# A change to a kernel

A Trainium2 kernel in Tile for eight cores. Each change is traced through the code before it is run; then its result is given, and at the end why.

## The inputs

From the reference program:

~~~python
kernel_name = 'mk_macaron_d1_jaxref_r8_3406a5'
~~~

The reference program's inputs, by name, type and shape, before any split over the cores:

~~~text
L0_attn_x: bfloat16 [4, 512, 128]
L0_attn_Wq: bfloat16 [128, 1024]
L0_attn_Wk: bfloat16 [128, 1024]
L0_attn_Wv: bfloat16 [128, 1024]
L0_attn_Wo: bfloat16 [1024, 128]
L0_ffn_router_w: bfloat16 [128, 8]
L0_ffn_w1: bfloat16 [8, 128, 128]
L0_ffn_w2: bfloat16 [8, 128, 128]
L0_ffn_shared_gate_up: bfloat16 [128, 256]
L0_ffn_shared_down: bfloat16 [128, 128]
L0_ffn_shared_gate_w: bfloat16 [128, 1]
~~~

## The kernel

This version passes the check below.

~~~python
from contextlib import contextmanager
import concourse.bass as bass
import concourse.tile as tile
from concourse import mybir
from concourse.masks import make_identity
F32 = mybir.dt.float32
BF = mybir.dt.bfloat16
H = mybir.dt.float16
ALU = mybir.AluOpType
ACT = mybir.ActivationFunctionType
AX = mybir.AxisListType
BIG = 1.0e30
ORDER = """
pA.0.@ST pQ.0.@m eA.0.#0 pA.2.@ST eQ.0.#1 pA.6.@o pV.0.1.@ST eA.6.#0 eA.2.#1 S.0.1.@S S.1.0.@S eV.0.1.#0 pQ.2.@m red.0.1 pB.0.@ST pV.2.0.@o
red.1.0 eB.0.#0 pQ.6.@ST eV.2.0.#0 S.0.2.@S eQ.6.#0 S.0.0.@S red.0.2 pB.1.@ST pV.3.0.@o eB.1.#0 red.0.0 pB.2.@ST eV.3.0.#0 S.1.3.@S eB.2.#0
S.1.1.@S red.1.3 pB.4.@ST eQ.2.#0 red.1.1 S.0.3.@S eB.4.#0 pQ.4.@ST red.0.3 pB.6.@ST eQ.4.#0 S.1.2.@S mmax.0 S.2.1.@S eB.6.#0 maxes.0
red.1.2 pA.4.@ST gneg.0.#1 pV.2.1.@o dd.0 eA.4.#0 pV.1.1.@m red.2.1 S.2.3.@S eV.1.1.#0 mmax.1 S.3.2.@S red.2.3 gtr.0.@m pV.1.0.@ST red.3.2
gev.0.#0 S.5.3.@S eV.1.0.#0 qk.0.1.@ST maxes.1 red.5.3 S.2.2.@S eV.2.1.#0 gneg.1.#1 dd.1 pV.3.1.@m red.2.2 S.3.3.@S eV.3.1.#0 bias.0.1
red.3.3 S.2.0.@S pexp.0.1 qk.0.0.@ST red.2.0 S.3.0.@S bias.0.0 red.3.0 S.5.2.@S pexp.0.0 pV.0.0.@m maxes.2 red.5.2 gneg.2.#1 S.3.1.@S dd.2
alpha.0 gtr.1.@ST eV.0.0.#0 red.3.1 gtr.2.@o S.4.3.@S gev.1.#0 qk.1.0.@ST red.4.3 S.5.0.@S bias.1.0 qk.1.1.@ST red.5.0 pexp.1.0 S.5.1.@S
bias.1.1 maxes.3 red.5.1 S.4.0.@S gneg.3.#1 dd.3 pexp.1.1 rsum.0.0.@m.h1 red.4.0 S.4.2.@S qk.2.1.@ST red.4.2 gev.2.#0 S.4.1.@S alpha.2
alpha.3 gtr.3.@o red.4.1 S.6.0.@S gev.3.#0 bias.2.1 alpha.1 maxes.5 qk.2.0.@ST red.6.0 gneg.5.#1 pexp.2.1 S.6.3.@S dd.5 bias.2.0 maxes.4
red.6.3 S.7.2.@S gneg.4.#1 pexp.2.0 dd.4 gtr.5.@o rsum.0.1 red.7.2 S.6.1.@S qk.3.0.@ST lscan.0 red.6.1 S.7.0.@S lnl.0 gev.5.#0 bias.3.0
esub.0.#1 red.7.0 gtr.4.@o pexp.3.0 qk.4.0.@ST gev.4.#1 S.6.2.@S S.7.3.@S wscan.0 bias.4.0 red.6.2 alpha.5 alpha.4 qk.4.1.@ST wexp.0
pexp.4.0 bias.4.1 wbc.0.#0 red.7.3 S.7.1.@S rsum.2.0.@o.h0 red.7.1 pexp.4.1 rsum.2.1 wtr.0.@m lscan.2 qk.3.1.@ST wmul.0.0.#1 bias.3.1 lnl.2
qk.5.0.@ST esub.2.#1 pexp.3.1 bias.5.0 rsum.4.0.@o.h1 maxes.6 wmul.0.1.#1 wscan.2 rsum.4.1 maxes.7 gneg.6.#1 rsum.3.0.@m.h1 wexp.2 dd.6
pexp.5.0 lscan.4 rsum.1.0.@ST.h0 wbc.2.#1 rsum.1.1 gneg.7.#1 rsum.3.1 dd.7 lscan.1 wtr.2.@o lscan.3 alpha.6 lnl.1 gtr.6.@ST wmul.2.0.#0
lnl.3 gtr.7.@m esub.1.#1 gev.6.#0 qk.5.1.@ST lnl.4 bias.5.1 wscan.1 alpha.7 wmul.2.1.#0 wexp.1 qk.6.1.@ST pexp.5.1 bias.6.1 wbc.1.#0
gev.7.#1 pv.2.@o esub.4.#0 esub.3.#0 wscan.4 wscan.3 pexp.6.1 wtr.1.@m oev.2.#1 qk.7.0.@ST wmul.1.0.#0 bias.7.0 wexp.3 wexp.4 qk.6.0.@ST
pexp.7.0 wbc.4.#0 bias.6.0 wmul.1.1.#0 rsum.5.0.@o.h1 wbc.3.#0 rsum.5.1 wtr.4.@m pexp.6.0 lscan.5 qk.7.1.@ST wmul.4.0.#1 bias.7.1 lnl.5
wtr.3.@o pexp.7.1 esub.5.#1 rsum.6.0.@ST.h0 rsum.6.1 wscan.5 wmul.4.1.#1 wmul.3.0.#0 pv.1.@m wexp.5 wbc.5.#0 lscan.6 wmul.3.1.#0
rsum.7.0.@ST.h0 oev.1.#0 rsum.7.1 lnl.6 pv.4.@m esub.6.#0 lscan.7 wscan.6 lnl.7 wexp.6 wtr.5.@o esub.7.#0 oev.4.#0 wbc.6.#0 wscan.7 pv.3.@ST
wmul.5.0.#1 wexp.7 wbc.7.#0 wtr.6.@m oev.3.#0 pv.0.@ST wmul.5.1.#1 wmul.6.0.#1 wtr.7.@o oev.0.#0 pv.5.@ST wmul.7.0 wo.0.0.@S wo.0.1.@S
oev.5.#0 wo.4.0 wo.2.0 wo.3.0 wo.4.1 wo.1.1 wmul.6.1.#1 wo.1.0 wmul.7.1 pv.6.@m pv7.0.@ST oev.6.#1 pv7.1.@ST oev7.0.#0 wo.5.0 wo.6.0
oev7.1.#0 wo.7.0 wo.6.1 wo.2.1 wo.3.1 wo.5.1 wo.7.1
"""
def input_shard_spec():
    return {"L0_attn_x": (("core_a", "core_b"), None, None)}
def kernel(tc, ins, outs):
    nc = tc.nc
    out = outs[0]
    x_d = ins["L0_attn_x"]
    with (
        tc.tile_pool(name="const", bufs=1) as cp,
        tc.tile_pool(name="work", bufs=2) as wp,
        tc.tile_pool(name="psum", bufs=1, space=bass.MemoryType.PSUM) as pp,
    ):
        pid = nc.partition_id()
        half = pid & 1
        partner = (pid & 6) + (1 - half)
        x_sb = cp.tile([128, 4, 128], BF, name="x_sb")
        nc.sync.dma_start(out=x_sb[:], in_=x_d[0].rearrange("(p t) d -> p t d", p=128))
        rw = cp.tile([128, 9], BF, name="rw")
        nc.scalar.dma_start(out=rw[:, 0:8], in_=ins["L0_ffn_router_w"][:, :])
        nc.scalar.dma_start(out=rw[:, 8:9], in_=ins["L0_ffn_shared_gate_w"][:, :])
        w1 = cp.tile([128, 8, 128], BF, name="w1")
        nc.sync.dma_start(out=w1[:], in_=ins["L0_ffn_w1"].rearrange("e d f -> d e f"))
        sgu = cp.tile([128, 256], BF, name="sgu")
        nc.sync.dma_start(out=sgu[:], in_=ins["L0_ffn_shared_gate_up"][:, :])
        w2 = cp.tile([128, 8, 128], BF, name="w2")
        nc.sync.dma_start(out=w2[:], in_=ins["L0_ffn_w2"].rearrange("e f d -> f e d"))
        sd = cp.tile([128, 128], BF, name="sd")
        nc.sync.dma_start(out=sd[:], in_=ins["L0_ffn_shared_down"][:, :])
        wq = cp.tile([128, 1024], BF, name="wq")
        nc.sync.dma_start(out=wq[:], in_=ins["L0_attn_Wq"][:, :])
        wk = cp.tile([128, 1024], BF, name="wk")
        nc.sync.dma_start(out=wk[:], in_=ins["L0_attn_Wk"][:, :])
        wv = cp.tile([128, 1024], BF, name="wv")
        nc.sync.dma_start(out=wv[:], in_=ins["L0_attn_Wv"][:, :])
        wo = cp.tile([128, 8, 128], BF, name="wo")
        nc.sync.dma_start(out=wo[:], in_=ins["L0_attn_Wo"].rearrange("(p r) n -> r p n", r=128))
        nc.scalar.preload_act_table_set("sqrt_and_others")
        ident = cp.tile([128, 128], H, name="ident")
        make_identity(nc, ident[:])
        ind8 = cp.tile([128, 8], H, name="ind8")
        ind8f = cp.tile([128, 8], F32, name="ind8f")
        nc.vector.tensor_reduce(out=ind8f[:], in_=ident[:].rearrange("p (j i) -> p j i", i=16), axis=AX.X, op=ALU.add)
        nc.vector.tensor_copy(ind8[:], ind8f[:])
        indP = cp.tile([128, 8, 16], H, name="indP")
        nc.gpsimd.memset(indP[:], 0.0)
        for r0 in (0, 64):
            nc.gpsimd.tensor_copy(indP[r0:r0 + 8], ident[r0:r0 + 8, r0:r0 + 8].unsqueeze(2).to_broadcast([8, 8, 16]))
        NG = 32
        rst = cp.tile([128, NG], F32, name="rst")
        nc.vector.memset(rst[:], 0.0)
        nc.vector.memset(rst[:].rearrange("p (a j) -> p a j", j=8)[:, :, 0:1], -BIG)
        gna = cp.tile([128, 8, 2, 2, 64], H, name="gna")
        nc.gpsimd.memset(gna[:].bitcast(F32), 0.0)
        dda = cp.tile([128, 8, 2, 4, 8], F32, name="dda")
        nc.gpsimd.memset(dda[:, :, 0], -BIG)
        nc.gpsimd.memset(dda[:, :, 1], 0.0)
        gns = [gna[:, k] for k in range(8)]
        dds = [dda[:, k] for k in range(8)]
        msk = cp.tile([128, NG], F32, name="msk")
        nc.gpsimd.memset(msk[:], 1.0)
        nc.gpsimd.memset(msk[:].rearrange("p (a j) -> p a j", j=8)[:, :, 7:8], 0.0)
        last = {}
        region = [0, False]
        placed = {}
        def after(a, b):
            if region[1] and placed.get(id(b)) == region[0]:
                return
            tc.add_manual_dep(a.ins, b.ins.name, mybir.DependencyInfo(mybir.DependencyClass.NoSync, mybir.DependencyReason.DATA), reason="order")
        def place(i):
            placed[id(i)] = region[0] if region[1] else -1
            return i
        @contextmanager
        def in_order():
            region[0] += 1
            with tc.manual_schedule():
                region[1] = True
                yield
                region[1] = False
        def load_set(name):
            i = place(nc.scalar.preload_act_table_set(name))
            if "act" in last:
                after(i, last["act"])
            last["set"] = i
        def act(*a, **k):
            i = place(nc.scalar.activation(*a, **k))
            if "set" in last:
                after(i, last["set"])
            last["act"] = i
            return i
        def layernorm(xin, nm, produce=None):
            st = [wp.tile([128, 6], F32, name=f"st_{nm}", bufs=6) for _ in range(2)]
            mv = [wp.tile([128, 2], F32, name=f"mv_{nm}", bufs=6) for _ in range(2)]
            sd_ = [wp.tile([128, 1], F32, name=f"sd_{nm}", bufs=6) for _ in range(2)]
            rs = [wp.tile([128, 1], F32, name=f"rs_{nm}", bufs=6) for _ in range(2)]
            xn = [wp.tile([128, 128], H, name=f"xn_{nm}", bufs=6) for _ in range(2)]
            xc = [wp.tile([128, 128], F32, name=f"xc_{nm}", bufs=6) for _ in range(2)]
            for t in range(2):
                if produce is not None:
                    produce(t)
                nc.vector.bn_stats(out=st[t][:], in_=xin[t])
                nc.vector.bn_aggr(out=mv[t][:], in_=st[t][:])
                act(sd_[t][:], mv[t][:, 1:2], ACT.Sqrt, bias=eps[:, 0:1])
            for t in range(2):
                nc.vector.tensor_scalar(out=xc[t][:], in0=xin[t], scalar1=mv[t][:, 0:1], scalar2=None, op0=ALU.subtract)
            for t in range(2):
                nc.vector.reciprocal(rs[t][:], sd_[t][:])
                nc.vector.tensor_scalar(out=xn[t][:], in0=xc[t][:], scalar1=rs[t][:], scalar2=None, op0=ALU.mult)
            load_set("silu_and_others" if nm != "b" else "natural_log_exp_and_others")
            xnT = wp.tile([128, 256], H, name=f"xnT_{nm}")
            ps = [pp.tile([128, 128], H, name=f"tp_{nm}", tag=tag) for tag in "mo"]
            for t in range(2):
                tr = nc.tensor.transpose(ps[t][:], xn[t][:], ident[:])
            if nm == "a":
                warmers(1, 512, "S", tr)
            for t in range(2):
                nc.vector.tensor_copy(xnT[:, t * 128:(t + 1) * 128], ps[t][:])
            return xnT
        def ffn(xnT, xin, xout, nm):
            mm = nc.tensor.matmul
            lgp = pp.tile([128, 2, 9], F32, name=f"lg_{nm}", tag="m")
            for t in range(2):
                mm(lgp[:, t, :], lhsT=xnT[:, t * 128:(t + 1) * 128], rhs=rw[:], start=True, stop=True)
            hs = [pp.tile([128, 256], F32, name=f"hs_{nm}", tag="S", bufs=2) for _ in range(2)]
            for k in range(2):
                mm(hs[k][:], lhsT=sgu[:, k * 128:(k + 1) * 128], rhs=xnT[:], start=True, stop=True)
            hh = {0: pp.tile([128, 2, 256], F32, name=f"h0_{nm}", tag="o")[:]}
            h26 = pp.tile([128, 4, 256], F32, name=f"h2_{nm}", tag="ST", bufs=2)
            hh[2], hh[6] = h26[:, 0:2], h26[:, 2:4]
            hh[4] = pp.tile([128, 2, 256], F32, name=f"h4_{nm}", tag="ST", bufs=2)[:]
            for e in (0, 2, 6, 4):
                for k in range(2):
                    mm(hh[e][:, k, :], lhsT=w1[:, e + k, :], rhs=xnT[:], start=True, stop=True)
            ss = wp.tile([128, 8, 256], H, name=f"ss_{nm}")
            sg = wp.tile([128, 256], H, name=f"sg_{nm}")
            act(sg[:], hs[0][:], ACT.Silu)
            m8 = wp.tile([128, 2, 8], F32, name=f"m8_{nm}")
            for t in range(2):
                nc.vector.max(out=m8[:, t, :], in_=lgp[:, t, 0:8])
            ex = wp.tile([128, 2, 10], F32, name=f"ex_{nm}")
            nc.vector.tensor_copy(ex[:, :, 8:9], lgp[:, :, 8:9])
            nc.vector.tensor_tensor(out=ex[:, :, 9:10], in0=m8[:, :, 1:2], in1=m8[:, :, 0:1], op=ALU.subtract)
            nc.vector.tensor_tensor(out=ex[:, :, 0:8], in0=lgp[:, :, 0:8], in1=m8[:, :, 0:1].to_broadcast([128, 2, 8]), op=ALU.subtract)
            th = wp.tile([128, 2, 10], F32, name=f"th_{nm}")
            act(th[:], ex[:], ACT.Tanh, scale=0.5)
            tk = wp.tile([128, 2, 2, 8], F32, name=f"tk_{nm}")
            nc.vector.tensor_tensor(out=tk[:], in0=lgp[:, :, 0:8].unsqueeze(2).to_broadcast([128, 2, 2, 8]), in1=m8[:, :, 0:2].unsqueeze(3).to_broadcast([128, 2, 2, 8]), op=ALU.is_ge)
            sg2 = wp.tile([128, 2, 8], F32, name=f"sg2_{nm}")
            nc.vector.scalar_tensor_tensor(out=sg2[:], in0=tk[:, :, 0], scalar=-2.0, in1=tk[:, :, 1], op0=ALU.mult, op1=ALU.add)
            sw = wp.tile([128, 2, 1], F32, name=f"sw_{nm}")
            nc.vector.tensor_scalar(out=sw[:], in0=th[:, :, 8:9], scalar1=0.25, scalar2=0.25, op0=ALU.mult, op1=ALU.add)
            cw = wp.tile([128, 2, 8], H, name=f"cw_{nm}")
            for t in range(2):
                nc.vector.scalar_tensor_tensor(out=cw[:, t, :], in0=sg2[:, t, :], scalar=th[:, t, 9:10], in1=tk[:, t, 1], op0=ALU.mult, op1=ALU.add)
            pl = nc.gpsimd
            dn = wp.tile([128, 2, 10], F32, name=f"dn_{nm}")
            pl.tensor_scalar(out=dn[:], in0=th[:], scalar1=-1.0, scalar2=1.0, op0=ALU.mult, op1=ALU.add)
            up1 = wp.tile([128, 2, 8], F32, name=f"up1_{nm}")
            pl.tensor_scalar(out=up1[:], in0=th[:, :, 0:8], scalar1=2.0, scalar2=2.0, op0=ALU.mult, op1=ALU.add)
            rd = wp.tile([128, 2, 8], F32, name=f"rd_{nm}")
            act(ss[:, 0:2], hh[0], ACT.Silu)
            act(ss[:, 2:4], hh[2], ACT.Silu)
            su = wp.tile([128, 1, 256], H, name=f"su_{nm}")
            hcs = {8: su}
            nc.vector.tensor_tensor(out=su[:, 0], in0=sg[:], in1=hs[1][:], op=ALU.mult)
            nc.vector.reciprocal(rd[:], dn[:, :, 0:8])
            pl.tensor_tensor(out=up1[:], in0=up1[:], in1=rd[:], op=ALU.mult)
            for w in (4, 2, 1):
                pl.tensor_tensor(out=up1[:, :, 0:w], in0=up1[:, :, 0:w], in1=up1[:, :, w:2 * w], op=ALU.add)
            den = wp.tile([128, 2, 1], F32, name=f"den_{nm}")
            pl.tensor_tensor(out=den[:], in0=up1[:, :, 0:1], in1=dn[:, :, 9:10], op=ALU.mult)
            act(ss[:, 4:6], hh[4], ACT.Silu)
            act(ss[:, 6:8], hh[6], ACT.Silu)
            if nm == "a":
                load_set("sqrt_and_others")
            def bcast(e, n, cb):
                for k in range(n):
                    for t in range(2):
                        nc.tensor.transpose(cb[:, k, t * 128:(t + 1) * 128], cw[:, t, e + k:e + k + 1].to_broadcast([128, 128]), ident[:])
            def weigh(e, n, cb, s):
                hcs[e] = wp.tile([128, n, 256], H, name=f"hc_{nm}", bufs=5)
                nc.vector.tensor_tensor(out=hcs[e][:], in0=s, in1=cb, op=ALU.mult)
            def down(e, n, acc):
                for k in range(n):
                    for t in range(2):
                        w = w2[:, e + k, :] if e < 8 else sd[:]
                        last["down"] = mm(acc[:, t, :], lhsT=hcs[e][:, k, t * 128:(t + 1) * 128], rhs=w, start=(e + k in (0, 8) and t == 0), stop=(e + k in (7, 8)), skip_group_check=True)
            def cbt(tag, bufs):
                return pp.tile([128, 2, 256], H, name=f"cb_{nm}", tag=tag, bufs=bufs)
            cb0 = cbt("m", 1)
            bcast(0, 2, cb0)
            cb1 = cbt("S", 2)
            bcast(2, 2, cb1)
            weigh(0, 2, cb0[:], ss[:, 0:2])
            cb2 = cbt("S", 2)
            bcast(4, 2, cb2)
            weigh(2, 2, cb1[:], ss[:, 2:4])
            cb3 = cbt("m", 1)
            bcast(6, 2, cb3)
            y = pp.tile([128, 2, 128], F32, name=f"y_{nm}", tag="o")
            down(0, 2, y)
            weigh(4, 2, cb2[:], ss[:, 4:6])
            down(2, 2, y)
            ys = pp.tile([128, 2, 128], F32, name=f"ys_{nm}", tag="ST", bufs=2)
            down(8, 1, ys)
            down(4, 2, y)
            weigh(6, 2, cb3[:], ss[:, 6:8])
            rec = wp.tile([128, 2], F32, name=f"rec_{nm}")
            nc.vector.reciprocal(rec[:], den[:, :, 0])
            down(6, 2, y)
            tmp = wp.tile([128, 2, 128], F32, name=f"tmp_{nm}")
            for t in range(2):
                nc.vector.scalar_tensor_tensor(out=tmp[:, t, :], in0=ys[:, t, :], scalar=sw[:, t, :], in1=xin[:, t, :], op0=ALU.mult, op1=ALU.add)
            def finish(t):
                nc.vector.scalar_tensor_tensor(out=xout[:, t, :], in0=y[:, t, :], scalar=rec[:, t:t + 1], in1=tmp[:, t, :], op0=ALU.mult, op1=ALU.add)
            return finish
        eps = cp.tile([128, 1], F32, name="eps")
        nc.vector.memset(eps[:], 1e-5)
        idx = cp.tile([128, 4], H, name="idx")
        warm = cp.tile([128, 512], H, name="warm")
        nc.vector.memset(warm[:].bitcast(F32), 0.0)
        nc.vector.tensor_copy(idx[:, 0:1], warm[:, bass.ds(half, 1)])
        def warmers(n, w, tag, dep):
            for _ in range(n):
                wps = pp.tile([128, 512], F32, name="wps", tag=tag, bufs=2)
                w_i = nc.tensor.matmul(wps[:, 0:w], lhsT=warm[:, 0:128], rhs=warm[:, 0:w], start=True, stop=True)
                if dep is not None:
                    after(w_i, dep)
        wps = pp.tile([128, 512], F32, name="wps", tag="S", bufs=2)
        nc.tensor.matmul(wps[:, 0:256], lhsT=warm[:, 0:128], rhs=warm[:, bass.ds(half * 256, 256)], start=True, stop=True)
        warmers(4, 512, "S", None)
        warmers(1, 256, "S", None)
        xo = x_sb[:, bass.ds(half * 2, 2), :]
        xnT = layernorm([xo[:, t, :] for t in range(2)], "a")
        x1 = cp.tile([128, 2, 128], F32, name="x1")
        with in_order():
            finish1 = ffn(xnT, xo, x1, "a")
        warmers(6, 256, "S", last["down"])
        x2T = layernorm([x1[:, t, :] for t in range(2)], "b", finish1)
        x1p = cp.tile([128, 2, 2, 128], BF, name="x1p")
        nc.gpsimd.tensor_copy(x1p[:, 0], x1[:])
        nc.gpsimd.tensor_tensor(out=x1p[:, 1], in0=x1[:], in1=x1p[:, 0], op=ALU.subtract)
        xall = cp.tile([128, 8, 256], H, name="xall")
        with tc.collective(replica_groups=[list(range(8))], shared_outs=[xall[:]], sems=1) as cc:
            (recv,) = cc.sems
            inc = cc.remote_dma_broadcast_einops(xall[:], x2T[:], remote_sem=recv, repeat="R p f -> S p R f")
            cc.wait_inc(recv, inc, acquire=[xall[:]])
        QT = cp.tile([128, 8, 256], H, name="QT")
        KT = cp.tile([128, 8, 512], H, name="KT")
        V = cp.tile([128, 4, 16, 64], H, name="V")
        oT = cp.tile([128, 8, 256], H, name="oT")
        vec, sca, pool = nc.vector, nc.scalar, nc.gpsimd
        SPLIT = 2
        ts = {}
        BUFS = {"S": 2, "ST": 2, "m": 1, "o": 1}
        GROUP = {0: 1, 1: 1, 2: 2, 4: 2, 6: 2}
        def ptile(key, shape, dt, tag):
            if tag == "ST":
                big = pp.tile([128, 1024 if dt == F32 else 2048], dt, name="st", tag="ST", bufs=2)
                n = 1
                for d in shape[1:]:
                    n *= d
                t = big[:, 0:n]
                ts["big", key] = big
                if len(shape) == 3:
                    t = t.rearrange("p (a b) -> p a b", a=shape[1])
                elif len(shape) == 4:
                    t = t.rearrange("p (a b c) -> p a b c", a=shape[1], b=shape[2])
            else:
                t = pp.tile(shape, dt, name=f"ps_{tag}", tag=tag, bufs=BUFS[tag])[:]
            ts[key] = t
            return t
        def wtile(key, shape, dt, bufs=8):
            ts[key] = wp.tile(shape, dt, name=f"w_{key[0]}", bufs=bufs)
            return ts[key]
        def evac(out, in_, alt, scale=None):
            if alt:
                if scale is None:
                    vec.tensor_copy(out, in_)
                else:
                    vec.tensor_scalar(out=out, in0=in_, scalar1=scale, scalar2=None, op0=ALU.mult)
            elif scale is None:
                sca.copy(out, in_)
            else:
                sca.activation(out, in_, ACT.Copy, scale=scale)
        theirs = xall[:].rearrange("p r f -> p (r f)")
        def proj2(out, w, p, n, rhs):
            for i in range(n):
                nc.tensor.matmul(out[:, i, :], lhsT=w[:, (p + i) * 128:(p + i + 1) * 128], rhs=rhs, start=True, stop=True)
        def o_pA(p, _, tag, alt, heat):
            proj2(ptile(("A", p), [128, 2, 256], F32, tag), wk, p, 2, x2T[:])
        def o_eA(p, _, tag, alt, heat):
            evac(KT[:, p:p + 2, 0:256], ts["A", p], alt)
        def o_pB(p, _, tag, alt, heat):
            proj2(ptile(("B", p), [128, GROUP[p], 256], F32, tag), wk, p, GROUP[p], theirs[:, bass.ds(partner * 256, 256)])
        def o_eB(p, _, tag, alt, heat):
            evac(KT[:, p:p + GROUP[p], 256:512], ts["B", p], alt)
        def o_pQ(p, _, tag, alt, heat):
            proj2(ptile(("Q", p), [128, 2, 256], F32, tag), wq, p, 2, x2T[:])
        def o_eQ(p, _, tag, alt, heat):
            evac(QT[:, p:p + 2, :], ts["Q", p], alt, 0.125)
        def o_pV(kt, a, tag, alt, heat):
            v = ptile(("V", kt, a), [128, 512], F32, tag)
            lhsT = x2T[:, kt * 128:(kt + 1) * 128] if kt < 2 else theirs[:, bass.ds(partner * 256 + (kt - 2) * 128, 128)]
            nc.tensor.matmul(v, lhsT=lhsT, rhs=wv[:, a * 512:(a + 1) * 512], start=True, stop=True)
        def o_eV(kt, a, tag, alt, heat):
            evac(V[:, kt, 8 * a:8 * a + 8, :].rearrange("p h d -> p (h d)"), ts["V", kt, a], alt)
        def o_S(p, k, tag, alt, heat):
            qt, par = divmod(k, 2)
            rows = slice(par * 64, par * 64 + 64)
            s = ptile(("S", p, k), [128, 512], F32, tag)
            if p < SPLIT:
                for q in range(2):
                    nc.tensor.matmul(s[:, q * 256:(q + 1) * 256], lhsT=QT[rows, p, q * 128:(q + 1) * 128], rhs=KT[rows, p, qt * 256:(qt + 1) * 256], start=True, stop=True)
            else:
                nc.tensor.matmul(s, lhsT=QT[rows, p, qt * 128:(qt + 1) * 128], rhs=KT[rows, p, :], start=True, stop=True)
        def o_red(p, k, tag, alt, heat):
            for n in ("bm", "bo"):
                if (n, p) not in ts and (n == "bm" or p < SPLIT):
                    wtile((n, p), [128, 4, 8], F32)
            if p < SPLIT:
                o = ts["bm" if k < 2 else "bo", p][:].rearrange("p (q r) j -> p q r j", r=2)[:, :, k % 2, :]
                vec.tensor_reduce(out=o, in_=ts["S", p, k].rearrange("p (q t j i) -> p q j t i", q=2, j=8, i=16), axis=AX.XY, op=ALU.max)
            else:
                vec.tensor_reduce(out=ts["bm", p][:, k, :], in_=ts["S", p, k].rearrange("p (t j i) -> p j t i", j=8, i=16), axis=AX.XY, op=ALU.max)
        def o_mmax(p, _, tag, alt, heat):
            vec.tensor_tensor(out=ts["bm", p][:], in0=ts["bm", p][:], in1=ts["bo", p][:], op=ALU.max)
        def o_maxes(p, _, tag, alt, heat):
            m = wtile(("mx", p), [128, NG], F32)
            vec.tensor_tensor_scan(out=m[:], data0=rst[:], data1=ts["bm", p][:].rearrange("p a j -> p (a j)"), initial=-BIG, op0=ALU.add, op1=ALU.max)
        def gview(p):
            return gns[p].rearrange("p a b s -> p (a b) s")[:, :, 0:8], ts["mx", p][:].rearrange("p (a j) -> p a j", j=8)
        def o_gneg(p, _, tag, alt, heat):
            g, m3 = gview(p)
            (pool if alt else vec).tensor_scalar(out=g, in0=m3, scalar1=-1.0, scalar2=None, op0=ALU.mult)
        def o_dd(p, _, tag, alt, heat):
            g, m3 = gview(p)
            dd = dds[p]
            pool.tensor_tensor(out=dd[:, 0, :, 1:8], in0=g[:, :, 1:8], in1=g[:, :, 0:7], op=ALU.subtract)
            pool.tensor_tensor(out=dd[:, 1, :, 0:7], in0=m3[:, :, 0:7], in1=g[:, :, 1:8], op=ALU.add)
        def o_gtr(p, _, tag, alt, heat):
            gp = ptile(("gp", p), [128, 2, 128], H, tag)
            for qt in range(2):
                nc.tensor.transpose(gp[:, qt, :], gns[p][:, qt].rearrange("p b s -> p (b s)"), ident[:])
        def o_gev(p, _, tag, alt, heat):
            gT = wtile(("gT", p), [128, 256], H)
            evac(gT[:], ts["gp", p].rearrange("p a b -> p (a b)"), alt)
        def o_alpha(p, _, tag, alt, heat):
            al = wtile(("al", p), [128, NG], F32)
            act(al[:], dds[p][:, 0].rearrange("p a j -> p (a j)"), ACT.Exp)
        def o_qk(p, kk, tag, alt, heat):
            if ("PT", p) not in ts:
                wtile(("PT", p), [128, 2, 4, 256], H, bufs=8)
            st = ptile(("st", p, kk), [128, 2, 2, 256], F32, tag)
            for k1 in range(2):
                kt = 2 * kk + k1
                for par in range(2):
                    rows = slice(par * 64, par * 64 + 64)
                    nc.tensor.matmul(st[:, par, k1, :], lhsT=KT[rows, p, kt * 128:(kt + 1) * 128], rhs=QT[rows, p, :], start=(k1 == 0), stop=False, skip_group_check=True)
        def o_bias(p, kk, tag, alt, heat):
            for k1 in range(2):
                for par in range(2):
                    rows = slice(par * 64, par * 64 + 64)
                    nc.tensor.matmul(ts["st", p, kk][:, par, k1, :], lhsT=indP[rows].rearrange("p j i -> p (j i)"), rhs=ts["gT", p][rows, :], start=False, stop=True, skip_group_check=True)
        def o_pexp(p, kk, tag, alt, heat):
            act(ts["PT", p][:, :, 2 * kk:2 * kk + 2, :], ts["st", p, kk], ACT.Exp)
        def o_rsum(p, kk, tag, alt, heat):
            if kk == 0:
                ptile(("rp", p), [128, NG], F32, tag)
                if tag == "ST":
                    for _ in range(heat):
                        nc.tensor.matmul(ts["big", ("rp", p)][:, 512:1024], lhsT=warm[:, 0:128], rhs=warm[:], start=True, stop=True)
            for c in range(4):
                qt, par = divmod(c, 2)
                for kt in (2 * kk, 2 * kk + 1):
                    nc.tensor.matmul(ts["rp", p][:, c * 8:c * 8 + 8], lhsT=ts["PT", p][:, par, kt, qt * 128:(qt + 1) * 128], rhs=ind8[:], start=(kt == 0 and c == 0), stop=(kt == 3), skip_group_check=True)
        def o_lscan(p, _, tag, alt, heat):
            l = wtile(("l", p), [128, NG], F32)
            vec.tensor_tensor_scan(out=l[:], data0=ts["al", p][:], data1=ts["rp", p], initial=0.0, op0=ALU.mult, op1=ALU.add)
        def o_lnl(p, _, tag, alt, heat):
            ln = wtile(("ln", p), [128, NG], F32)
            act(ln[:], ts["l", p][:], ACT.Ln)
        def o_esub(p, _, tag, alt, heat):
            e = wtile(("e", p), [128, NG], F32)
            (pool if alt else vec).tensor_tensor(out=e[:], in0=dds[p][:, 1].rearrange("p a j -> p (a j)"), in1=ts["ln", p][:], op=ALU.subtract)
        def o_wscan(p, _, tag, alt, heat):
            lw = wtile(("lw", p), [128, NG], F32)
            vec.tensor_tensor_scan(out=lw[:, ::-1], data0=msk[:, ::-1], data1=ts["e", p][:, ::-1], initial=0.0, op0=ALU.mult, op1=ALU.add)
        def o_wexp(p, _, tag, alt, heat):
            w = wtile(("w", p), [128, NG], H)
            act(w[:], ts["lw", p][:], ACT.Exp)
        def o_wbc(p, _, tag, alt, heat):
            w16 = wtile(("w16", p), [128, 4, 128], H)
            (vec if alt else pool).tensor_copy(w16[:].rearrange("p a (j i) -> p (a j) i", i=16), ts["w", p][:].unsqueeze(2).to_broadcast([128, NG, 16]))
        def o_wtr(p, _, tag, alt, heat):
            W = ptile(("W", p), [128, 2, 256], H, tag)
            for c in range(4):
                qt, par = divmod(c, 2)
                nc.tensor.transpose(W[:, par, qt * 128:(qt + 1) * 128], ts["w16", p][:, c, :], ident[:])
        def o_wcp(p, _, tag, alt, heat):
            w = wtile(("Ws", p), [128, 2, 256], H)
            sca.copy(w[:].rearrange("p a b -> p (a b)"), ts["W", p].rearrange("p a b -> p (a b)"))
        def o_wmul(p, i, tag, alt, heat):
            PT, W = ts["PT", p], ts["W", p]
            if ("Ws", p) in ts:
                par, kk = divmod(i, 2)
                v = PT[:, par, 2 * kk:2 * kk + 2]
                pool.tensor_tensor(out=v, in0=v, in1=ts["Ws", p][:, par, :].unsqueeze(1).to_broadcast([128, 2, 256]), op=ALU.mult)
            elif alt:
                if i == 0:
                    vec.tensor_tensor(out=PT[:], in0=PT[:], in1=W.unsqueeze(2).to_broadcast([128, 2, 4, 256]), op=ALU.mult)
            elif p < 7:
                vec.tensor_tensor(out=PT[:, i], in0=PT[:, i], in1=W[:, i, :].unsqueeze(1).to_broadcast([128, 4, 256]), op=ALU.mult)
            else:
                q = slice(i * 128, i * 128 + 128)
                vec.tensor_tensor(out=PT[:, :, :, q], in0=PT[:, :, :, q], in1=W[:, :, q].unsqueeze(2).to_broadcast([128, 2, 4, 128]), op=ALU.mult)
        def pv_mm(o, p, q):
            for kt in range(4):
                for par in range(2):
                    nc.tensor.matmul(o[par * 64:par * 64 + 64, :], lhsT=V[:, kt, 2 * p + par, :], rhs=ts["PT", p][:, par, kt, q], start=(kt == 0), stop=(kt == 3))
        def o_pv(p, _, tag, alt, heat):
            pv_mm(ptile(("op", p), [128, 256], F32, tag), p, slice(0, 256))
        def o_oev(p, _, tag, alt, heat):
            evac(oT[:, p, :], ts["op", p], alt)
        def o_pv7(q, _, tag, alt, heat):
            pv_mm(ptile(("op7", q), [128, 128], F32, tag), 7, slice(q * 128, q * 128 + 128))
        def o_oev7(q, _, tag, alt, heat):
            evac(oT[:, 7, q * 128:(q + 1) * 128], ts["op7", q], alt)
        def o_wo(p, qt, tag, alt, heat):
            first = ("ap", qt) not in ts
            if first:
                ptile(("ap", qt), [128, 128], F32, tag or "S")
                ts["wo", qt] = 0
                for k in range(2):
                    nc.tensor.matmul(ts["ap", qt], lhsT=ident[:], rhs=x1p[:, k, qt, :], start=(k == 0), stop=False, skip_group_check=True)
            ts["wo", qt] += 1
            last["wo"] = nc.tensor.matmul(ts["ap", qt], lhsT=oT[:, p, qt * 128:(qt + 1) * 128], rhs=wo[:, p, :], start=False, stop=(ts["wo", qt] == 8), skip_group_check=True)
        table = {k[2:]: f for k, f in list(locals().items()) if k.startswith("o_")}
        order = in_order()
        order.__enter__()
        for word in ORDER.split():
            f = word.split(".")
            ids = [int(v) for v in f[1:] if v.isdigit()] + [0]
            opt = {v[0]: v[1:] for v in f[1:] if not v.isdigit()}
            table[f[0]](ids[0], ids[1], opt.get("@"), int(opt.get("#", 0)), int(opt.get("h", 0)))
        order.__exit__(None, None, None)
        x2 = cp.tile([128, 2, 128], F32, name="x2")
        load_set("sqrt_and_others")
        warmers(6, 256, "ST", last["wo"])
        x3T = layernorm([ts["ap", t] for t in range(2)], "c")
        for t in range(2):
            nc.scalar.copy(x2[:, t], ts["ap", t])
        mine = cp.tile([128, 2, 128], BF, name="mine")
        with in_order():
            finish3 = ffn(x3T, x2[:], mine, "c")
            for t in range(2):
                finish3(t)
        every = cp.tile([128, 8, 256], BF, name="every")
        flat = mine[:].rearrange("p t d -> p (t d)")
        full = out.rearrange("b (p h t) d -> p b h (t d)", p=128, h=2)
        with tc.collective(replica_groups=[list(range(8))], shared_outs=[every[:]], sems=4) as cc:
            parts = [slice(32 * k, 32 * k + 32) for k in range(4)]
            incs = [cc.remote_dma_broadcast_einops(every[q], flat[q], remote_sem=sem, repeat="R p f -> S p R f") for q, sem in zip(parts, cc.sems)]
            for q, sem, inc in zip(parts, cc.sems, incs):
                cc.wait_inc(sem, inc, acquire=[every[q]])
        for q, eng in zip(parts, (nc.sync, nc.scalar) * 2):
            eng.dma_start(out=full[q], in_=every[q].rearrange("p (b h) f -> p b h f", h=2))
~~~

## The check

Each version is built for the chip and then run in the instruction-level simulator with its race detector on. The run must end, and the outputs must be finite and agree with the reference within bounds. A version can fail by a data race, a semaphore race, a deadlock, NaN or inf, wrong values, a read of memory that it has not written, or a refusal by the build. The simulator fills memory that was never written with NaN and refuses most reads of bytes that still belong to an earlier tile. Tile gives a tile its slot at its first write; tiles of one tag take their slots in the order in which the code first writes them, while other ready work may be reordered; a deadlock over slots is found when the kernel is built. The race detector takes semaphore waits and drains, with what follows from them, as order. Queue order serves between TensorE's matmuls and transposes, except in the row-tile case below; on another engine it does not order a compute instruction's write after an earlier compute instruction's read, whatever the distance. It also counts as data races, when nothing orders them, two engines on one PSUM bank and 32-partition quadrant, reads included; two matmuls from different row tiles of one tiling mode into one bank and quadrant; and two Pool instructions in which different Q7 cores both read or both write the same 16 partitions, the cores being counted from each operand's start partition. A wait on an engine's compute instruction covers its earlier compute instructions. Most reads of SBUF or PSUM bytes last written under another tensor's name are refused, padding included.

## Change 1, to the kernel above

~~~diff
--- before.py
+++ after.py
@@ -124,23 +124,28 @@
             return i
         def layernorm(xin, nm, produce=None):
             st = [wp.tile([128, 6], F32, name=f"st_{nm}", bufs=6) for _ in range(2)]
-            mv = [wp.tile([128, 2], F32, name=f"mv_{nm}", bufs=6) for _ in range(2)]
-            sd_ = [wp.tile([128, 1], F32, name=f"sd_{nm}", bufs=6) for _ in range(2)]
-            rs = [wp.tile([128, 1], F32, name=f"rs_{nm}", bufs=6) for _ in range(2)]
+            one = nm == "a"
+            mvb = [wp.tile([128, 2, 2], F32, name=f"mv_{nm}", bufs=6) for _ in range(2)]
+            sdb = [wp.tile([128, 2], F32, name=f"sd_{nm}", bufs=6) for _ in range(2)]
+            rsb = [wp.tile([128, 2], F32, name=f"rs_{nm}", bufs=6) for _ in range(2)]
+            mv, sd_, rs = ([v[0 if one else t][:, t] if v is mvb else v[0 if one else t][:, t:t + 1] for t in range(2)] for v in (mvb, sdb, rsb))
             xn = [wp.tile([128, 128], H, name=f"xn_{nm}", bufs=6) for _ in range(2)]
-            xc = [wp.tile([128, 128], F32, name=f"xc_{nm}", bufs=6) for _ in range(2)]
             for t in range(2):
                 if produce is not None:
                     produce(t)
                 nc.vector.bn_stats(out=st[t][:], in_=xin[t])
-                nc.vector.bn_aggr(out=mv[t][:], in_=st[t][:])
-                act(sd_[t][:], mv[t][:, 1:2], ACT.Sqrt, bias=eps[:, 0:1])
-            for t in range(2):
-                nc.vector.tensor_scalar(out=xc[t][:], in0=xin[t], scalar1=mv[t][:, 0:1], scalar2=None, op0=ALU.subtract)
-            for t in range(2):
-                nc.vector.reciprocal(rs[t][:], sd_[t][:])
-                nc.vector.tensor_scalar(out=xn[t][:], in0=xc[t][:], scalar1=rs[t][:], scalar2=None, op0=ALU.mult)
+                if not one:
+                    nc.vector.bn_aggr(out=mv[t], in_=st[t][:])
+                    act(sd_[t], mv[t][:, 1:2], ACT.Sqrt, bias=eps[:, 0:1])
+            if one:
+                for t in range(2):
+                    nc.vector.bn_aggr(out=mv[t], in_=st[t][:])
+                act(sdb[0][:], mvb[0][:, :, 1], ACT.Sqrt, bias=eps[:, 0:1])
             load_set("silu_and_others" if nm != "b" else "natural_log_exp_and_others")
+            for t in range(2):
+                if not (one and t):
+                    nc.vector.reciprocal(rsb[0][:] if one else rs[t], sdb[0][:] if one else sd_[t])
+                nc.vector.tensor_scalar(out=xn[t][:], in0=xin[t], scalar1=mv[t][:, 0:1], scalar2=rs[t], op0=ALU.subtract, op1=ALU.mult)
             xnT = wp.tile([128, 256], H, name=f"xnT_{nm}")
             ps = [pp.tile([128, 128], H, name=f"tp_{nm}", tag=tag) for tag in "mo"]
             for t in range(2):
@@ -162,58 +167,62 @@
             h26 = pp.tile([128, 4, 256], F32, name=f"h2_{nm}", tag="ST", bufs=2)
             hh[2], hh[6] = h26[:, 0:2], h26[:, 2:4]
             hh[4] = pp.tile([128, 2, 256], F32, name=f"h4_{nm}", tag="ST", bufs=2)[:]
-            for e in (0, 2, 6, 4):
+            def up(e):
                 for k in range(2):
                     mm(hh[e][:, k, :], lhsT=w1[:, e + k, :], rhs=xnT[:], start=True, stop=True)
-            ss = wp.tile([128, 8, 256], H, name=f"ss_{nm}")
+            up(0)
+            up(2)
+            up(6)
+            ss = {e: wp.tile([128, 2, 256], H, name=f"ss_{nm}{e}") for e in (0, 2, 4)}
+            ss[6], ss[7] = (wp.tile([128, 1, 256], H, name=f"ss_{nm}{e}") for e in (6, 7))
             sg = wp.tile([128, 256], H, name=f"sg_{nm}")
             act(sg[:], hs[0][:], ACT.Silu)
             m8 = wp.tile([128, 2, 8], F32, name=f"m8_{nm}")
             for t in range(2):
                 nc.vector.max(out=m8[:, t, :], in_=lgp[:, t, 0:8])
-            ex = wp.tile([128, 2, 10], F32, name=f"ex_{nm}")
+            ex = wp.tile([128, 2, 9], F32, name=f"ex_{nm}")
             nc.vector.tensor_copy(ex[:, :, 8:9], lgp[:, :, 8:9])
-            nc.vector.tensor_tensor(out=ex[:, :, 9:10], in0=m8[:, :, 1:2], in1=m8[:, :, 0:1], op=ALU.subtract)
-            nc.vector.tensor_tensor(out=ex[:, :, 0:8], in0=lgp[:, :, 0:8], in1=m8[:, :, 0:1].to_broadcast([128, 2, 8]), op=ALU.subtract)
-            th = wp.tile([128, 2, 10], F32, name=f"th_{nm}")
+            nc.vector.tensor_tensor(out=ex[:, :, 0:8], in0=m8[:], in1=m8[:, :, 0:1].to_broadcast([128, 2, 8]), op=ALU.subtract)
+            th = wp.tile([128, 2, 9], F32, name=f"th_{nm}")
             act(th[:], ex[:], ACT.Tanh, scale=0.5)
             tk = wp.tile([128, 2, 2, 8], F32, name=f"tk_{nm}")
             nc.vector.tensor_tensor(out=tk[:], in0=lgp[:, :, 0:8].unsqueeze(2).to_broadcast([128, 2, 2, 8]), in1=m8[:, :, 0:2].unsqueeze(3).to_broadcast([128, 2, 2, 8]), op=ALU.is_ge)
             sg2 = wp.tile([128, 2, 8], F32, name=f"sg2_{nm}")
             nc.vector.scalar_tensor_tensor(out=sg2[:], in0=tk[:, :, 0], scalar=-2.0, in1=tk[:, :, 1], op0=ALU.mult, op1=ALU.add)
-            sw = wp.tile([128, 2, 1], F32, name=f"sw_{nm}")
-            nc.vector.tensor_scalar(out=sw[:], in0=th[:, :, 8:9], scalar1=0.25, scalar2=0.25, op0=ALU.mult, op1=ALU.add)
-            cw = wp.tile([128, 2, 8], H, name=f"cw_{nm}")
-            for t in range(2):
-                nc.vector.scalar_tensor_tensor(out=cw[:, t, :], in0=sg2[:, t, :], scalar=th[:, t, 9:10], in1=tk[:, t, 1], op0=ALU.mult, op1=ALU.add)
+            cw = [wp.tile([128, 8], H, name=f"cw_{nm}{t}") for t in range(2)]
+            for t in range(2):
+                nc.vector.scalar_tensor_tensor(out=cw[t][:], in0=sg2[:, t, :], scalar=th[:, t, 1:2], in1=tk[:, t, 1], op0=ALU.mult, op1=ALU.add)
             pl = nc.gpsimd
-            dn = wp.tile([128, 2, 10], F32, name=f"dn_{nm}")
-            pl.tensor_scalar(out=dn[:], in0=th[:], scalar1=-1.0, scalar2=1.0, op0=ALU.mult, op1=ALU.add)
+            dn = wp.tile([128, 2, 8], F32, name=f"dn_{nm}")
+            pl.tensor_scalar(out=dn[:], in0=th[:, :, 0:8], scalar1=-1.0, scalar2=1.0, op0=ALU.mult, op1=ALU.add)
             up1 = wp.tile([128, 2, 8], F32, name=f"up1_{nm}")
             pl.tensor_scalar(out=up1[:], in0=th[:, :, 0:8], scalar1=2.0, scalar2=2.0, op0=ALU.mult, op1=ALU.add)
             rd = wp.tile([128, 2, 8], F32, name=f"rd_{nm}")
-            act(ss[:, 0:2], hh[0], ACT.Silu)
-            act(ss[:, 2:4], hh[2], ACT.Silu)
+            act(ss[0][:], hh[0], ACT.Silu)
+            act(ss[2][:], hh[2], ACT.Silu)
+            nc.vector.reciprocal(rd[:], dn[:])
             su = wp.tile([128, 1, 256], H, name=f"su_{nm}")
             hcs = {8: su}
             nc.vector.tensor_tensor(out=su[:, 0], in0=sg[:], in1=hs[1][:], op=ALU.mult)
-            nc.vector.reciprocal(rd[:], dn[:, :, 0:8])
+            sw = wp.tile([128, 2, 1], F32, name=f"sw_{nm}")
+            pl.tensor_scalar(out=sw[:], in0=th[:, :, 8:9], scalar1=0.25, scalar2=0.25, op0=ALU.mult, op1=ALU.add)
             pl.tensor_tensor(out=up1[:], in0=up1[:], in1=rd[:], op=ALU.mult)
             for w in (4, 2, 1):
                 pl.tensor_tensor(out=up1[:, :, 0:w], in0=up1[:, :, 0:w], in1=up1[:, :, w:2 * w], op=ALU.add)
             den = wp.tile([128, 2, 1], F32, name=f"den_{nm}")
-            pl.tensor_tensor(out=den[:], in0=up1[:, :, 0:1], in1=dn[:, :, 9:10], op=ALU.mult)
-            act(ss[:, 4:6], hh[4], ACT.Silu)
-            act(ss[:, 6:8], hh[6], ACT.Silu)
+            pl.tensor_tensor(out=den[:], in0=up1[:, :, 0:1], in1=dn[:, :, 1:2], op=ALU.mult)
+            act(ss[4][:], hh[4], ACT.Silu)
+            for e in (6, 7):
+                act(ss[e][:], hh[6][:, e - 6:e - 5], ACT.Silu)
             if nm == "a":
                 load_set("sqrt_and_others")
             def bcast(e, n, cb):
-                for k in range(n):
-                    for t in range(2):
-                        nc.tensor.transpose(cb[:, k, t * 128:(t + 1) * 128], cw[:, t, e + k:e + k + 1].to_broadcast([128, 128]), ident[:])
-            def weigh(e, n, cb, s):
-                hcs[e] = wp.tile([128, n, 256], H, name=f"hc_{nm}", bufs=5)
-                nc.vector.tensor_tensor(out=hcs[e][:], in0=s, in1=cb, op=ALU.mult)
+                for t in range(2):
+                    for k in range(n):
+                        nc.tensor.transpose(cb[:, k, t * 128:(t + 1) * 128], cw[t][:, e + k:e + k + 1].to_broadcast([128, 128]), ident[:])
+            def weigh(e, n, cb):
+                hcs[e] = wp.tile([128, n, 256], H, name=f"hc_{nm}{e}")
+                nc.vector.tensor_tensor(out=hcs[e][:], in0=ss[e][:], in1=cb, op=ALU.mult)
             def down(e, n, acc):
                 for k in range(n):
                     for t in range(2):
@@ -223,30 +232,34 @@
                 return pp.tile([128, 2, 256], H, name=f"cb_{nm}", tag=tag, bufs=bufs)
             cb0 = cbt("m", 1)
             bcast(0, 2, cb0)
+            up(4)
             cb1 = cbt("S", 2)
             bcast(2, 2, cb1)
-            weigh(0, 2, cb0[:], ss[:, 0:2])
+            weigh(0, 2, cb0[:])
             cb2 = cbt("S", 2)
             bcast(4, 2, cb2)
-            weigh(2, 2, cb1[:], ss[:, 2:4])
+            weigh(2, 2, cb1[:])
             cb3 = cbt("m", 1)
             bcast(6, 2, cb3)
             y = pp.tile([128, 2, 128], F32, name=f"y_{nm}", tag="o")
             down(0, 2, y)
-            weigh(4, 2, cb2[:], ss[:, 4:6])
+            weigh(4, 2, cb2[:])
+            ys = pp.tile([128, 2, 128], F32, name=f"ys_{nm}", tag="S", bufs=2)
+            down(8, 1, ys)
             down(2, 2, y)
-            ys = pp.tile([128, 2, 128], F32, name=f"ys_{nm}", tag="ST", bufs=2)
-            down(8, 1, ys)
+            weigh(6, 1, cb3[:, 0:1])
+            weigh(7, 1, cb3[:, 1:2])
             down(4, 2, y)
-            weigh(6, 2, cb3[:], ss[:, 6:8])
             rec = wp.tile([128, 2], F32, name=f"rec_{nm}")
             nc.vector.reciprocal(rec[:], den[:, :, 0])
-            down(6, 2, y)
-            tmp = wp.tile([128, 2, 128], F32, name=f"tmp_{nm}")
-            for t in range(2):
-                nc.vector.scalar_tensor_tensor(out=tmp[:, t, :], in0=ys[:, t, :], scalar=sw[:, t, :], in1=xin[:, t, :], op0=ALU.mult, op1=ALU.add)
+            down(6, 1, y)
+            down(7, 1, y)
+            tmp = [wp.tile([128, 128], F32, name=f"tmp_{nm}{t}") for t in range(2)]
+            nc.vector.scalar_tensor_tensor(out=tmp[0][:], in0=ys[:, 0, :], scalar=sw[:, 0, :], in1=xin[:, 0, :], op0=ALU.mult, op1=ALU.add)
+            nc.scalar.activation(tmp[1][:], ys[:, 1, :], ACT.Copy, scale=sw[:, 1, :])
+            pl.tensor_tensor(out=tmp[1][:], in0=tmp[1][:], in1=xin[:, 1, :], op=ALU.add)
             def finish(t):
-                nc.vector.scalar_tensor_tensor(out=xout[:, t, :], in0=y[:, t, :], scalar=rec[:, t:t + 1], in1=tmp[:, t, :], op0=ALU.mult, op1=ALU.add)
+                nc.vector.scalar_tensor_tensor(out=xout[:, t, :], in0=y[:, t, :], scalar=rec[:, t:t + 1], in1=tmp[t][:], op0=ALU.mult, op1=ALU.add)
             return finish
         eps = cp.tile([128, 1], F32, name="eps")
         nc.vector.memset(eps[:], 1e-5)
@@ -269,8 +282,8 @@
         x1 = cp.tile([128, 2, 128], F32, name="x1")
         with in_order():
             finish1 = ffn(xnT, xo, x1, "a")
-        warmers(6, 256, "S", last["down"])
-        x2T = layernorm([x1[:, t, :] for t in range(2)], "b", finish1)
+            warmers(13, 256, "S", None)
+            x2T = layernorm([x1[:, t, :] for t in range(2)], "b", finish1)
         x1p = cp.tile([128, 2, 2, 128], BF, name="x1p")
         nc.gpsimd.tensor_copy(x1p[:, 0], x1[:])
         nc.gpsimd.tensor_tensor(out=x1p[:, 1], in0=x1[:], in1=x1p[:, 0], op=ALU.subtract)
@@ -479,11 +492,12 @@
             table[f[0]](ids[0], ids[1], opt.get("@"), int(opt.get("#", 0)), int(opt.get("h", 0)))
         order.__exit__(None, None, None)
         x2 = cp.tile([128, 2, 128], F32, name="x2")
-        load_set("sqrt_and_others")
-        warmers(6, 256, "ST", last["wo"])
-        x3T = layernorm([ts["ap", t] for t in range(2)], "c")
-        for t in range(2):
-            nc.scalar.copy(x2[:, t], ts["ap", t])
+        with in_order():
+            load_set("sqrt_and_others")
+            warmers(10, 256, "ST", None)
+            x3T = layernorm([ts["ap", t] for t in range(2)], "c")
+            for t in range(2):
+                nc.scalar.copy(x2[:, t], ts["ap", t])
         mine = cp.tile([128, 2, 128], BF, name="mine")
         with in_order():
             finish3 = ffn(x3T, x2[:], mine, "c")
~~~

### Trace

1. The hunks, in order.
 - Layernorm: `mvb`, `sdb`, `rsb` replace the `[128,2]`/`[128,1]` statistics. With `one` (nm "a") a single tile carries both t. `xc` is removed, subtract and multiply are fused, and `load_set` moves before the reciprocals.
 - ffn, first half: `up(e)` is a function. `ss` is split into tiles 0, 2, 4, 6, 7, `ex`/`th` have 9 columns, `dn` has 8, `cw` is two tiles, and `sw` moves to Pool.
 - `bcast` loops t outermost, and `hc` tiles get one name each.
 - ffn, second half: `up(4)` moves after `bcast(0)`, `ys` moves from tag ST to tag S, and weigh/down 6 splits into 6 and 7. `tmp` becomes two tiles, tmp[1] made by ScalarE and Pool.
 - 13 warmers on S and layernorm b join the first `in_order`.
 - Layernorm c, 10 warmers on ST and the x2 copies get their own `in_order`.

2. Statistics indexing. For "a", t=0 gives `mvb[0][:, 0]` and t=1 gives `mvb[0][:, 1]`, each [128,2] of a [128,2,2] tile. Both `bn_aggr` calls run before `act(sdb[0][:], mvb[0][:, :, 1], ...)`, which reads the variance of both t as [128,2]. The guard `not (one and t)` runs the reciprocal once, at t=0, over both columns of `sdb[0]`. For "b" and "c", t=1 uses `mvb[1][:, 1]` and `sdb[1][:, 1:2]`. The other half stays unwritten, and no line reads it. For "a", `mvb[1]`, `sdb[1]` and `rsb[1]` are never written; a slot comes at the first write, so they take none.

3. Is the fused `tensor_scalar` legal? `scalar1=mv[t][:, 0:1]` and `scalar2=rs[t]` are both fp32 [128,1]. The Trainium skill (VectorE) requires two pointer scalars in one instruction to share a dtype, and they do. The one tensor input is bf16 SBUF, fp32 SBUF or fp32 PSUM, and the output is fp16 SBUF. The value is (x − mean)·rs as before.

4. Routing arithmetic. `max` returns the 8 logits in order, so `ex[:, :, 0:8] = m8 - m8[0]` is a permutation of the old differences. Column 1 is m1 − m0, the old column 9. `up1` times `rd` is 2(1+th)/(1−th) per logit, and only its sum is used, so the permutation is harmless. `den` multiplies by `dn[:, :, 1:2]`, formerly `dn[:, :, 9:10]`, the same value. `cw[t]` uses `th[:, t, 1:2]`, also the same. Column 8 still carries the gate and `sw` is 0.25·th+0.25. `dn[:]` and `rd` are both [128,2,8]. Since th ≤ 0 in the first eight columns, dn is at least 1 and the reciprocal is finite.

5. Expert pieces. `ss[6]`, `ss[7]` are [128,1,256]; `hh[6][:, e - 6:e - 5]` gives rows 0 and 1. `weigh(6, 1, cb3[:, 0:1])` and `weigh(7, 1, cb3[:, 1:2])` match `bcast(6, 2, cb3)`. `down(6,1,y)` uses w2[:,6] and `down(7,1,y)` uses w2[:,7]. For `y`, start is true only at e+k=0, t=0, and stop is at 7. The start clears the bank's bits; t=1 overwrites, and k=1 onward adds. For `ys`, e+k=8 starts at t=0, and t=1 finds clear bits and overwrites. `y` (tag o) and `ys` (tag S) lie in different banks, so the start for `ys` does not touch `y`, although `y`'s group is open.

6. Slots of tag S in the ffn: hs0, hs1, cb1, cb2, ys, then warmers. Does any first write precede, in code order, the last read that frees its slot? cb1 needs hs0, read by `act(sg...)`, earlier. cb2 needs hs1, read by the `su` multiply, earlier. ys needs cb1, read by `weigh(2...)`, earlier. The first warmer can take cb2's slot after `weigh(4...)`; ys's slot is free after the two tmp reads, both before `warmers(13...)`. A warmer has no reader, so later warmers follow. No wait points forward.

7. Tags m and o: lgp is read by max, `ex` and `tk` before cb0. cb0 is read by `weigh(0)` before cb3. cb3 is read by weigh 6 and 7 before layernorm's tp on m. `y` on o follows h0's reader `act(ss[0]...)`. tp on o for t=1 follows both `finish1` calls, since `produce(t)` is in the first loop. These close.

8. Moved `up(4)`: could PE and the others block one another? `bcast(0)` waits for `cw`, hence `th`, hence vector work on lgp. ScalarE's `th` precedes ss0, and its `ss[4]` comes after. Vector's `reciprocal(rd)` waits for Pool's `dn`, which waits only for `th`. Then `su`, `weigh(0)` and `weigh(2)` need ss0 and ss2, made from `up(0)` and `up(2)`, both earlier on PE. `weigh(4)` needs `up(4)`, ahead of cb2 on PE. No cycle. hh[4] is the second ST tile; h26 is first written earlier, by `up(2)`, as created.

9. tmp: VectorE reads `ys[:, 0, :]` and ScalarE reads `ys[:, 1, :]`, one bank and the same quadrants. The Trainium skill (PSUM) says that two engines reading one bank × quadrant collide. Is there an order? Both are reads of one Tile tensor, and Tile's bank-level tracking serialises a same-bank pair of two engines within a tensor, reads included. Manual scheduling fixes positions; nothing printed turns off the dependency tracking. The same tracking covers `x2` copies beside the vector reads of `ts["ap", t]`.

10. tmp operands: Copy takes a pointer scale [128,1] fp32 from Pool's `sw`, ready from `th`. The skill page on ScalarE allows per-partition scale and lists copy in every table set, so the bare `nc.scalar.activation` after `load_set` is safe. Pool then adds `xin[:, 1, :]` in SBUF; no PSUM operand. For "a" that operand has the runtime offset `half*2`, new on Pool. The expression is already used on vector and tensor, and `partner*256` is first computed inside a region on PE, so a per-engine computation in a region is established. All operands of this Pool add start at partition 0, so each core stays on its own partitions. ScalarE to Pool to Vector on tmp[1] is tracked by tile.

11. Regions and table loads. `after` skips the manual edge only where both instructions carry the same region number, where code order stands. In region 1: silu acts, sqrt load, Sqrt acts for b, then natural_log load, in that order. The ORDER acts get an edge to that load, region numbers differing. In the layernorm-c region `load_set("sqrt_and_others")` gets an edge from the last ORDER act; Sqrt acts, silu load and copies follow. Copy runs under silu.

12. Layernorm c slots: `ap` tiles hold both S slots; the x2 copies free them before hs_c in the next region. The ST warmers need pv7's slots, read by oev7 earlier. tp on m and o follow oev.6 and wmul.7.

13. Space: xc returns 3 × 6 × 512 = 9 KiB. hc goes from 10 to 16 KiB, so the total falls.

14. Weighing: no step left a fault. The riskiest access is the pair of reads of `ys` from VectorE and ScalarE; Tile's same-bank serialisation within a tensor closes it. The smaller doubt is the Pool add with the runtime offset. The forecast is a pass.

Verdict before the run: it passes the check (chance of passing: 83 in 100).

### Result

The version read memory that it had not written, or went out of bounds.

~~~text
concourse.bass_interp.WorkerFailure: Worker process crashed during simulation: 1 (exit code 1), 2 (exit code 1), 3 (exit code 1), 4 (exit code 1), 5 (exit code 1), 6 (exit code 1), 7 (exit code 1), 8 (exit code 1)
Worker 1 raised RuntimeError: Attempt to read data for psum tensor h4_a_214 (id: 15) accessed memory that's uninitialized
(The other workers' errors are in this exception's `raised`, and on stderr.)
~~~

## Trying a fix

The message names `h4_a`, the PSUM tile behind `hh[4]` in the first ffn, read before it was written. Its only reader is `act(ss[4][:], hh[4], ACT.Silu)`, and its only writer is now `up(4)`. The change moved `up(4)` below `bcast(0, 2, cb0)`, but left the Silu above the definition of `bcast`. In code order the read comes first, so no earlier write exists for it to wait on; step 8 checks the engines' queues and misses this. The call with nm "c" has the same slip. A repair must issue the read after `up(4)`, while keeping the matmuls behind `bcast(0)`. The Silu of pieces 6 and 7 and `load_set("sqrt_and_others")` must move with it: otherwise ScalarE would load the sqrt set before Silu of `hh[4]`.

~~~diff
--- before.py
+++ after.py
@@ -212,9 +212,4 @@
             den = wp.tile([128, 2, 1], F32, name=f"den_{nm}")
             pl.tensor_tensor(out=den[:], in0=up1[:, :, 0:1], in1=dn[:, :, 1:2], op=ALU.mult)
-            act(ss[4][:], hh[4], ACT.Silu)
-            for e in (6, 7):
-                act(ss[e][:], hh[6][:, e - 6:e - 5], ACT.Silu)
-            if nm == "a":
-                load_set("sqrt_and_others")
             def bcast(e, n, cb):
                 for t in range(2):
@@ -234,4 +229,9 @@
             bcast(0, 2, cb0)
             up(4)
+            act(ss[4][:], hh[4], ACT.Silu)
+            for e in (6, 7):
+                act(ss[e][:], hh[6][:, e - 6:e - 5], ACT.Silu)
+            if nm == "a":
+                load_set("sqrt_and_others")
             cb1 = cbt("S", 2)
             bcast(2, 2, cb1)
~~~

The Silu of `hh[4]` now follows its two matmuls and waits for them, in both ffn calls. Each engine keeps its own order of instructions, and no tile is added. The new wait runs from `cw` through `bcast(0)` and `up(4)` to `ss[4]`, and `cw` needs only earlier ScalarE work, so it closes no cycle. The shared reads of `ys` and the Pool add with the runtime offset remain as smaller doubts. Chance of passing: 88 in 100.

The patched version passed the check.

The run confirms that issuing the Silu after `up(4)` ends the failure; the patched version was not run on a chip. The patch cures the fault and gives up no ordering on ScalarE. Calling `up(4)` before the Silu, above `bcast(0, 2, cb0)`, would also mend it, but lose that placement. "must move with it" is too strong: the Silus of pieces 6 and 7 read what `up(6)` wrote earlier.

## Why change 1 failed

Tile takes its dependencies from the access history as the code issues instructions, so a read is ordered only behind writes that the code has already issued. Before the change the loop over `(0, 2, 6, 4)` issued every write of `hh` ahead of the first Silu, and the wait came of itself. In the failing version the two matmuls, issued later, could only be ordered behind the read.

A chip's results would be wrong too: the Trainium skill's PSUM page says that nothing resets the data within a process, so Silu would take whatever the bank held, and expert pair 4 would be weighed from stale values with no error.

The trace in hindsight. Step 8 went wrong. It says "ScalarE's `th` precedes ss0, and its `ss[4]` comes after", and looked only for a circular wait, taking for granted that the Silu would wait for `up(4)`. It never compared the two positions in the code, though the diff shows both: the Silu stays above `def bcast`, and the call is added below it.

Steps 6 and 7 asked, for slots, whether a first write precedes the read that frees its slot; the same question was not put to the contents. Step 8 is also wrong that `su` needs ss0 or ss2: it reads `sg` and `hs[1]`. Step 10 is wrong that the `half*2` offset is already used on tensor: TensorE uses `half * 256`, and only VectorE used `half * 2` before. Neither slip bears on the failure. Step 14's "no step left a fault" falls with step 8.

To carry over. When a change moves a producing call later in Tile code, find every read meant to take what it writes and check that it is still issued after that write, because a read traced before a write gets no dependency on it.
